# A change to a kernel

A Trainium2 kernel in raw Bass. Each change is traced through the code before it is run; then its result is given, and at the end why.

## The inputs

From the reference program:

~~~python
kernel_name = 'mk_conv_preact_d2_conv_nchw512_r4_0d3fc5'
~~~

The reference program's inputs, by name, type and shape:

~~~text
x: float32 [16, 128, 16, 16]
L0_conv_g_norm: float32 [128]
L0_conv_q_w1: float32 [128, 128]
L0_conv_q_dw: float32 [128, 1, 3, 3]
L0_conv_k_w1: float32 [128, 128]
L0_conv_k_dw: float32 [128, 1, 3, 3]
L0_conv_v_w1: float32 [128, 128]
L0_conv_v_dw: float32 [128, 1, 3, 3]
L0_conv_out_w: float32 [128, 128]
L0_conv_g_out: float32 [128]
L1_conv_w_qkv: float32 [384, 128]
L1_conv_w_dw: float32 [384, 1, 5, 5]
L1_conv_w_pw: float32 [384, 8, 1, 1]
L1_conv_w_proj: float32 [128, 256]
L1_conv_bn_gamma: float32 [128]
L1_conv_bn_beta: float32 [128]
L1_conv_bn_mean: float32 [128]
L1_conv_bn_var: float32 [128]
~~~

## The kernel

This version passes the check below. Parts that the changes do not touch are left out, as marked.

~~~python
from contextlib import ExitStack
import concourse.bass as bass
from concourse import mybir
F32 = mybir.dt.float32
F32R = mybir.dt.float32r
I32 = mybir.dt.int32
ALU = mybir.AluOpType
ACT = mybir.ActivationFunctionType
AX = mybir.AxisListType
P = 128
C = 128
B, HH, WW = 16, 16, 16
NPOS = HH * WW
PAIRS = B // 2
PC = 2 * NPOS
XL, XH = 4, 4
CG = 8
NG = 3 * C // CG
GT = C // CG
HD0 = 16
HD1 = 8
NH1 = C // HD1
K0, K1 = 3, 5
PITCH0 = WW + K0 // 2
PITCH1 = WW + K1 // 2
PAD = 16
FRONT1 = 11
TSLOTS = 4
EPS = 1e-5
ATT_EPS = 1e-15
RSQRT_MAGIC = 1597463007.0
NEWTON = 3
def conv_blocks_kernel(nc, x, g_norm, q_w1, q_dw, k_w1, k_dw, v_w1, v_dw, out_w, g_out,
                       w_qkv, w_dw, w_pw, w_proj, bn_gamma, bn_beta, bn_mean, bn_var, out):
    ctx = ExitStack()
    with ctx:
        def sb(name, shape, dt=F32):
            return ctx.enter_context(nc.sbuf_tensor(name, shape, dt))
        def sem(name):
            return ctx.enter_context(nc.semaphore(name))
        xin = sb("xin", [P, B * NPOS])
        half0 = xin[:, :].rearrange("p (i n) -> p i n", i=PAIRS)
        xres = sb("xres", [P, PAIRS, PC])
        cin = sb("cin", [P, NG, B * HH])
        cpos = sb("cpos", [P, 3, PAIRS, XL, C])
        tband = sb("tband", [P, TSLOTS, K1 * C])
        taps1 = sb("taps1", [P, NG * K1 * PITCH1])
        ring_v = sb("ring_v", [P, 2, 2, XL, C + 1])
        ctxm = sb("ctxm", [P, 2, 2, C + NH1])
        zflat = cpos[0:CG].rearrange("p t i x c -> p (t i x c)")
        Z1, W0 = 4096, 8704
        zrow0 = zflat[:, 0:2 * PAD + NG * K0 * PITCH0]
        zrow1 = zflat[:, Z1:Z1 + 2 * PAD + NG * K1 * PITCH1]
        w0t = sb("w0t", [P, 3 * C])
        owt = sb("owt", [P, C])
        w1t = sb("w1t", [P, 3 * C])
        wpt = sb("wpt", [P, 2, C])
        pw = sb("pw", [P, NG, CG])
        ident = sb("ident", [P, P])
        mean4 = sb("mean4", [P, P])
        mask16 = sb("mask16", [P, P])
        mask8 = sb("mask8", [P, P])
        mask_c = sb("mask_c", [P, CG])
        mask_b = sb("mask_b", [P, 2])
        vecs = sb("vecs", [P, 6])
        bn_inv = sb("bn_inv", [P, 1])
        bn_bias = sb("bn_bias", [P, 1])
        gstats = sb("gstats", [P, B, 6])
        gmv = sb("gmv", [P, B, 2])
        gtmp = sb("gtmp", [P, 3, B])
        newt = sb("newt", [P, 3, B])
        gn_s = sb("gn_s", [P, B])
        gn_b = sb("gn_b", [P, B])
        lstats = sb("lstats", [P, XL, 6])
        lmv = sb("lmv", [P, 2, XL, 2])
        lnt = sb("lnt", [P, 4, XL])
        ln_s = sb("ln_s", [P, 2, XL])
        ln_b = sb("ln_b", [P, 2, XL])
        kneg = sb("kneg", [P, B])
        ksum = sb("ksum", [P, B])
        krec = sb("krec", [P, B])
        qmax = sb("qmax", [P, PAIRS * XL])
        qsum = sb("qsum", [P, PAIRS * XL])
        den = sb("den", [P, 2, 2, 2, NH1])
        cflat = cpos[:, :, :, :, :].rearrange("p t i x c -> p (t i x c)")
        wst = [cflat[:, W0 + n * C:W0 + (n + 1) * C] for n in range(9)]
        wproj = cflat[:, W0 + 7 * C:W0 + 9 * C]
        pwst = cflat[:, W0 + 9 * C:W0 + 9 * C + 3 * CG].rearrange("p (t c) -> p t c", t=3)
        pwrep = cflat[:, W0 + 10 * C:W0 + 13 * C].rearrange("p (t x c) -> p t x c", t=3, x=WW)
        dwst0 = cflat[0:CG, W0 + 13 * C:W0 + 13 * C + NG * K0 * K0]
        dwst1 = cflat[0:CG, W0 + 17 * C:W0 + 17 * C + NG * K1 * K1]
        with nc.sbuf_tensor("rings", [P, 5, 2, PC], F32) as rings:
            ring_a, ring_b, ring_c, ring_d, ring_e = (rings[:, n] for n in range(5))
        band_parts = sb("band_parts", [P, TSLOTS, 2, K1 * C], F32R)
        with nc.sbuf_tensor("taps0", [P, NG * K0 * PITCH0], F32) as taps0:
            pass
        cin_parts = sb("cin_parts", [P, TSLOTS, 2, B * HH], F32R)
        bank = [ctx.enter_context(nc.psum_tensor(f"bank{n}", [P, 512], F32)) for n in range(8)]
        gn_sums = bank[3][:, 2 * C:4 * C], bank[7]
        s_x = [sem(f"x_quarter{n}_loaded") for n in range(4)]
        s_w0 = sem("block0_weights_loaded")
        s_w = sem("other_weights_loaded")
        s_dw = sem("taps_loaded")
        s_zero = sem("tap_rows_zeroed")
        s_z0 = sem("tap_rows0_ready")
        s_z1 = sem("tap_rows1_ready")
        s_t0 = sem("taps0_shifted")
        s_t1 = sem("taps1_shifted")
        s_pool = sem("pool_chain")
        s_ident = sem("identity_ready")
        s_const = sem("block_masks_ready")
        s_mask = sem("small_masks_ready")
        s_bnw = sem("bn_folded")
        s_wt = sem("weights_transposed")
        s_wte = sem("weights_out_of_psum")
        s_chain = sem("dve_chain")
        s_gnv = sem("gn_operand_ready")
        s_gnp = sem("gn_product_done")
        s_gn = sem("gn_ready")
        s_xp = sem("residual_ready")
        s_xg = sem("a_xg_ready")
        s_xgt = sem("a_xg_transposed")
        s_nrm_t = sem("a_normed_transposed")
        s_xn = sem("a_xn_ready")
        s_lmv = sem("ln_moments_ready")
        s_ln = sem("ln_ready")
        s_nrm = sem("normed_ready")
        s_qkv = sem("qkv_unit_done")
        s_cin = sem("conv_in_unit_ready")
        s_tb = sem("band_ready")
        s_hi = sem("high_parts_ready")
        s_lo = sem("low_parts_ready")
        s_grp = sem("conv_groups_done")
        s_ce = sem("conv_banks_free")
        s_qs = sem("a_q_shifted")
        s_qe = sem("a_q_exp")
        s_qn = sem("a_q_normed")
        s_kq = sem("a_kq_transposed")
        s_kn = sem("a_k_max_ready")
        s_ke = sem("a_k_exp_ready")
        s_qc = sem("a_q_channel_major")
        s_kt = sem("a_k_back_transposed")
        s_kp = sem("a_k_pos_major")
        s_vm = sem("a_v_masked")
        s_cx = sem("a_ctx_done")
        s_cm = sem("a_ctx_masked")
        s_o = sem("a_attn_done")
        s_th = sem("a_tanh_ready")
        s_sl = sem("a_silu_ready")
        s_pr = sem("a_proj_done")
        s_zt = sem("a_z_transposed")
        s_x1 = sem("x1_ready")
        s_xg1 = sem("b_xg_ready")
        s_q1 = sem("b_q_ready")
# ... lines 155 to 169 left out
        def tile(t, xl):
            return t[:, xl * P:(xl + 1) * P]
        def image(t, b):
            return t.rearrange("p (n y b) -> p n y b", b=2, y=HH)[:, :, :, b]
        def image3(t, b):
            return t.rearrange("p (l h y b) -> p l h y b", l=XL, h=XH, b=2)[:, :, :, :, b]
        def natural(t):
            return t.rearrange("p (y h l) -> p l h y", h=XH, l=XL)
        def head_q(h):
            return cpos[:, 0, :, :, h * HD0:(h + 1) * HD0].rearrange("p i x d -> p (i x) d")
# ... lines 180 to 197 left out
        def _(pool):
            g = nc.gpsimd
            links = [0]
            def link(ins):
                links[0] += 1
                ins.then_inc(s_pool, 1)
                pool.wait_ge(s_pool, links[0])
# ... lines 205 to 208 left out
            def block_diagonal(m, w):
                mw = m[:, :].rearrange("p (n w) -> p n w", w=w)
                link(g.affine_select(out=mw, in_=mw, compare_op=ALU.is_ge, fill=0.0, base=0,
                                     pattern=[[-w, P // w], [0, w]], channel_multiplier=1))
                return g.affine_select(out=mw, in_=mw, compare_op=ALU.is_ge, fill=0.0, base=w - 1,
                                       pattern=[[w, P // w], [0, w]], channel_multiplier=-1)
# ... lines 215 to 221 left out
            def layernorm(n):
# ... lines 223 to 230 left out
                for k in range(NEWTON):
                    link(g.tensor_tensor(out=t, in0=y, in1=y, op=ALU.mult))
                    link(g.tensor_tensor(out=t, in0=t, in1=w, op=ALU.mult))
                    link(g.tensor_scalar(t, t, -0.5, 1.5, ALU.mult, ALU.add))
                    if k == NEWTON - 1 and n >= 2:
                        pool.wait_ge(s_nrm, n - 1)
                    link(g.tensor_tensor(out=y if k < NEWTON - 1 else scale, in0=t, in1=y, op=ALU.mult))
# ... lines 238 to 251 left out
            def mask_v(i, ready):
                for b in range(2):
                    last = g.tensor_scalar(ring_v[:, i % 2, b, :, 0:C], cpos[:, 2, i], mask_b[:, b:b + 1], 1.0,
                                           ALU.mult, ALU.mult)
                last.then_inc(ready, 1)
# ... lines 257 to 283 left out
        def _(act):
            a = nc.scalar
            for n, w in enumerate((q_w1, k_w1, v_w1, out_w)):
                act.dma_start(wst[n], w).then_inc(s_w0, 16)
            act.dma_start(vecs[:, 0:1], g_norm.rearrange("(c a) -> c a", a=1)).then_inc(s_w0, 16)
            for t, w in enumerate((q_dw, k_dw, v_dw)):
                n = GT * K0 * K0
                act.dma_start(dwst0[:, t * n:(t + 1) * n].rearrange("c (g k) -> c g k", g=GT),
# ... lines 292 to 297 left out
            act.dma_start(pwst, w_pw.rearrange("(t p) c h w -> p t (c h w)", t=3)).then_inc(s_w, 16)
            for n, vec in enumerate((g_out, bn_gamma, bn_beta, bn_mean, bn_var)):
                act.dma_start(vecs[:, n + 1:n + 2], vec.rearrange("(c a) -> c a", a=1)).then_inc(s_w, 16)
            act.wait_ge(s_ident, 1)
# ... lines 302 to 306 left out
            def normed(n, src, dst):
                act.wait_ge(s_ln, n + 1)
                for xl in range(XL):
                    last = a.activation(tile(dst, xl), tile(src, xl), ACT.Identity,
                                        scale=ln_s[:, n % 2, xl:xl + 1], bias=ln_b[:, n % 2, xl:xl + 1])
                last.then_inc(s_nrm, 1)
            def xg(i):
                if i >= 2:
                    act.wait_ge(s_xgt, i - 1)
                for b in range(2):
                    n = 2 * i + b
                    last = a.activation(image3(ring_a[:, i % 2, :], b), natural(xin[:, n * NPOS:(n + 1) * NPOS]),
                                        ACT.Identity, scale=gn_s[:, n:n + 1], bias=gn_b[:, n:n + 1])
                last.then_inc(s_xg, 1)
            def front_normed(i):
                if i >= 2:
                    act.wait_ge(s_nrm_t, i - 1)
                normed(i, bank[i % 2][:, :], ring_b[:, i % 2, :])
            def xn(i):
                act.wait_ge(s_nrm_t, i + 1)
                if i >= 2:
                    act.wait_ge(s_qkv, 3 * (i - 1))
                a.copy(ring_c[:, i % 2, :], bank[2 + i % 2][:, :]).then_inc(s_xn, 1)
            act.wait_ge(s_gn, 1)
            xg(0)
            for step in range(PAIRS + 2):
                if 0 <= step - 2 < PAIRS:
                    xn(step - 2)
                if step + 1 < PAIRS:
                    if step + 1 == PAIRS // 2:
                        act.wait_ge(s_gn, 2)
                    xg(step + 1)
                if 0 <= step - 1 < PAIRS:
                    front_normed(step - 1)
            act.wait_ge(s_wt, 2)
            a.copy(w1t[:, :], bank[4][:, 0:3 * C])
            a.copy(pw[:, :, :].rearrange("p g c -> p (g c)"), bank[2][:, 0:3 * C])
            a.copy(wpt[:, :, :].rearrange("p t c -> p (t c)"), bank[3][:, 0:2 * C]).then_inc(s_wte, 1)
            for h in range(C // HD0):
                for b in range(2):
                    last = a.copy(image3(xres[:, h, :], b), natural(xin[:, (2 * h + b) * NPOS:(2 * h + b + 1) * NPOS]))
                last.then_inc(s_xp, 1)
                act.wait_ge(s_qs, h + 1)
                a.activation(head_q(h), head_q(h), ACT.Exp).then_inc(s_qe, 1)
            def k_exp(i):
                act.wait_ge(s_kn, i + 1)
                if i >= 2:
                    act.wait_ge(s_kt, i - 1)
                for b in range(2):
                    n = 2 * i + b
                    last = a.activation(image(ring_a[:, i % 2, :], b), image(bank[0][:, :], b), ACT.Exp,
                                        bias=kneg[:, n:n + 1], accum_out=ksum[:, n:n + 1])
                last.then_inc(s_ke, 1)
            def q_out(i):
                if i >= 2:
                    act.wait_ge(s_o, i - 1)
                a.copy(ring_b[:, i % 2, :], bank[1][:, :]).then_inc(s_qc, 1)
            def k_out(i):
                act.wait_ge(s_kt, i + 1)
                if i >= 2:
                    act.wait_ge(s_cx, i - 1)
                a.copy(ring_c[:, i % 2, :], bank[2][:, :]).then_inc(s_kp, 1)
            def tanh(i):
                act.wait_ge(s_o, i + 1)
                if i >= 2:
                    act.wait_ge(s_pr, i - 1)
                a.activation(ring_d[:, i % 2, :], bank[4][:, :], ACT.Tanh, scale=0.5).then_inc(s_th, 1)
            def z_normed(i):
                if i >= 2:
                    act.wait_ge(s_zt, i - 1)
                normed(PAIRS + i, bank[5 + i % 2][:, :], ring_e[:, i % 2, :])
            def xg1(i):
                act.wait_ge(s_gn, 3 + i // (PAIRS // 2))
                act.wait_ge(s_kt, PAIRS) if i < 2 else act.wait_ge(s_qkv, 3 * PAIRS + 3 * (i - 1))
                for b in range(2):
                    n = 2 * i + b
                    last = a.activation(image(ring_a[:, i % 2, :], b), image(xres[:, i, :], b),
                                        ACT.Identity, scale=gn_s[:, n:n + 1], bias=gn_b[:, n:n + 1])
                last.then_inc(s_xg1, 1)
            def front1(i):
                act.wait_ge(s_cin, 3 * PAIRS + 3 * i + 1)
                act.wait_ge(s_o, PAIRS) if i < 2 else act.wait_ge(s_qt1, i - 1)
                a.activation(ring_b[:, i % 2, :], bank[0][:, :], ACT.Relu).then_inc(s_q1, 1)
                act.wait_ge(s_cin, 3 * PAIRS + 3 * i + 2)
                act.wait_ge(s_cx, PAIRS) if i < 2 else act.wait_ge(s_kv, i - 1)
                a.activation(ring_c[:, i % 2, :], bank[1][:, :], ACT.Relu).then_inc(s_k1, 1)
                act.wait_ge(s_cin, 3 * PAIRS + 3 * i + 3)
                for b in range(2):
                    last = a.activation(ring_v[:, i % 2, b, :, 0:C],
                                        bank[2][:, :].rearrange("p (x c) -> p x c", x=XL),
                                        ACT.Copy, scale=mask_b[:, b:b + 1])
                last.then_inc(s_v1, 1)
            def q_out1(n):
                act.wait_ge(s_qt1, n + 1)
                act.wait_ge(s_pr, PAIRS) if n < 2 else act.wait_ge(s_num, n - 1)
                a.activation(ring_d[:, n % 2, :].rearrange("p (b n y) -> p b n y", b=2, y=HH),
                             bank[3][:, :].rearrange("p (n y b) -> p b n y", b=2, y=HH),
                             ACT.Copy if n < PAIRS else ACT.Relu).then_inc(s_qc1, 1)
            def half_out(i):
                act.wait_ge(s_ot, i + 1)
                a.copy(half0[:, i, :], bank[7][:, :]).then_inc(s_half, 1)
            for step in range(FRONT1 + PAIRS + 4):
                if 0 <= step - 3 < PAIRS:
                    tanh(step - 3)
                if 0 <= step - 1 < PAIRS:
                    q_out(step - 1)
                if 0 <= step - 5 < PAIRS:
                    z_normed(step - 5)
                if 0 <= step - 1 < PAIRS:
                    k_out(step - 1)
                if step < PAIRS:
                    k_exp(step)
                n = step - FRONT1
                if 0 <= n - 4 < PAIRS:
                    half_out(n - 4)
                if 0 <= n - 1 < PAIRS:
                    q_out1(n - 1)
                if 0 <= n + 1 < PAIRS and n + 1 != PAIRS // 2:
                    xg1(n + 1)
                if 0 <= n < PAIRS:
                    front1(n)
                if n + 1 == PAIRS // 2:
                    xg1(n + 1)
            act.wait_ge(s_num, PAIRS)
            act.wait_ge(s_ot, PAIRS)
            for g in range(NG):
                if g >= TSLOTS:
                    act.wait_ge(s_grp, NG + g + 1)
                a.copy(cin_parts[:, g % TSLOTS, 0, :], cin[:, g, :])
                act.wait_ge(s_tb, NG + g + 1)
                a.copy(band_parts[:, g % TSLOTS, 0, :], tband[:, g % TSLOTS, :]).then_inc(s_hi, 1)
            def k_relu(i):
                act.wait_ge(s_kv, PAIRS + i - 1)
                a.activation(ring_c[:, i % 2, :], cpos[:, 1, i].rearrange("p x c -> p (x c)"),
                             ACT.Relu).then_inc(s_k1, 1)
            def half1_out(i):
                act.wait_ge(s_ot, PAIRS + i + 1)
                if i >= 2:
                    act.wait_ge(s_fin, i - 1)
                a.copy(ring_a[:, i % 2, :], bank[7][:, :]).then_inc(s_half, 1)
            def y_out(i):
                act.wait_ge(s_y, i + 1)
                if i >= 2:
                    act.wait_ge(s_out[i % 2], 16 * (i // 2))
                for b in range(2):
                    last = a.copy(natural(ring_b[:, i % 2, b * NPOS:(b + 1) * NPOS]), image3(xres[:, i, :], b))
                last.then_inc(s_yp, 1)
            act.wait_ge(s_ce, 2 + NG)
            for step in range(PAIRS + 4):
                if 0 <= step - 4 < PAIRS:
                    y_out(step - 4)
                if 0 <= step - 2 < PAIRS:
                    half1_out(step - 2)
                if step < PAIRS:
                    k_relu(step)
                    q_out1(PAIRS + step)
        @block.vector
        def _(dve):
            v = nc.vector
            links = [0]
            def link(ins, meanwhile=None):
                links[0] += 1
                n = links[0]
                ins.then_inc(s_chain, 1)
                if meanwhile:
                    meanwhile.pop(0)()
                dve.wait_ge(s_chain, n)
            def rsqrt(dst, var, n, work=None):
                w, y, t = newt[:, 0, 0:n], newt[:, 1, 0:n], newt[:, 2, 0:n]
                link(v.tensor_scalar(w, var, EPS, None, ALU.add), work)
                link(v.tensor_scalar(y.bitcast(I32), w.bitcast(I32), -0.5, RSQRT_MAGIC, ALU.mult, ALU.add), work)
                for k in range(NEWTON):
                    link(v.tensor_tensor(t, y, y, ALU.mult), work)
                    link(v.scalar_tensor_tensor(out=t, in0=t, scalar=-0.5, in1=w, op0=ALU.mult, op1=ALU.mult), work)
                    link(v.scalar_tensor_tensor(out=y if k < NEWTON - 1 else dst, in0=t, scalar=1.5, in1=y,
                                                op0=ALU.add, op1=ALU.mult), work)
            def tap_rows():
                dve.wait_ge(s_dw, 16 * 4)
                for n, (zrow, st, ks, pitch, ready) in enumerate(((zrow0, dwst0, K0, PITCH0, s_z0),
                                                                  (zrow1, dwst1, K1, PITCH1, s_z1))):
                    dve.wait_ge(s_zero, n + 1)
                    rows = zrow[:, PAD:PAD + NG * ks * pitch].rearrange("c (r n) -> c r n", n=pitch)
                    v.tensor_copy(rows[:, :, 0:ks],
                                  st.rearrange("c (r k) -> c r k", k=ks)[:, :, ::-1]).then_inc(ready, 1)
            def small_masks():
                v.tensor_reduce(mask_c[:, :], ident[:, :].rearrange("p (j o) -> p o j", o=CG), op=ALU.add, axis=AX.X)
                link(v.tensor_reduce(mask_b[:, :], ident[:, :].rearrange("p (h y b) -> p b h y", h=XH, b=2),
                                     op=ALU.add, axis=AX.XY))
                for s in range(2):
                    for xl in range(XL):
                        last = v.tensor_copy(ring_v[:, s, :, xl, C], mask_b[:, :])
                last.then_inc(s_mask, 1)
            def fold_batchnorm():
                dve.wait_ge(s_w, 16 * 8)
                for t in range(3):
                    v.tensor_copy(pwrep[:, t], pwst[:, t, :].unsqueeze(1).broadcast_to([P, WW, CG]))
                rsqrt(bn_inv[:, :], vecs[:, 5:6], 1)
                link(v.tensor_tensor(bn_bias[:, :], bn_inv[:, :], vecs[:, 2:3], ALU.mult))
                v.tensor_scalar(wproj, wproj, bn_bias[:, :], None, ALU.mult).then_inc(s_bnw, 1)
                link(v.tensor_tensor(bn_inv[:, :], bn_bias[:, :], vecs[:, 4:5], ALU.mult))
                v.tensor_tensor(bn_bias[:, :], vecs[:, 3:4], bn_inv[:, :], ALU.subtract)
            def gn_aggregate(c, b0, n):
                for b in range(b0, b0 + n):
                    last = v.bn_aggr(gmv[:, b, :], gstats[:, b, :])
                last.then_inc(s_gnv, 1)
            def gn_variance(c, b0, n, ps):
                m, d = gtmp[:, 0, 0:n], gtmp[:, 1, 0:n]
                dve.wait_ge(s_gnp, 2 * c + 1)
                dve.wait_ge(s_gnv, 2 * c + 1)
                link(v.tensor_copy(m, ps[:, 0:n]))
                link(v.tensor_tensor(d, gmv[:, b0:b0 + n, 0], m, ALU.subtract))
                link(v.tensor_tensor(d, d, d, ALU.mult))
                v.tensor_tensor(gmv[:, b0:b0 + n, 1], gmv[:, b0:b0 + n, 1], d, ALU.add).then_inc(s_gnv, 1)
            def gn_scale(c, b0, n, ps):
                dve.wait_ge(s_gnp, 2 * c + 2)
                link(v.tensor_copy(gtmp[:, 2, 0:n], ps[:, B:B + n]))
                rsqrt(gn_s[:, b0:b0 + n], gtmp[:, 2, 0:n], n)
                v.scalar_tensor_tensor(out=gn_b[:, b0:b0 + n], in0=gtmp[:, 0, 0:n], scalar=-1.0,
                                       in1=gn_s[:, b0:b0 + n], op0=ALU.mult, op1=ALU.mult).then_inc(s_gn, 1)
            def moments(n, src, work):
                if n >= 1:
                    dve.wait_ge(s_lmv, n)
                for xl in range(XL):
                    last = v.bn_stats(lstats[:, xl, :], tile(src, xl))
                link(last, work)
                if n >= 2:
                    dve.wait_ge(s_ln, n - 1)
                for xl in range(XL):
                    last = v.bn_aggr(lmv[:, n % 2, xl, :], lstats[:, xl, :])
                last.then_inc(s_lmv, 1)
            def conv_in(t, i, ps):
                v.transpose(cin[:, t * GT:(t + 1) * GT, 32 * i:32 * i + 32],
                            ps[:, :].rearrange("p (x g c) -> p g x c", x=XL, c=CG)).then_inc(s_cin, 1)
            def x_stats(b0, b1):
                for b in range(b0, b1):
                    if b % 4 == 0:
                        dve.wait_ge(s_x[b // 4], 16)
                    last = v.bn_stats(gstats[:, b, :], xin[:, b * NPOS:(b + 1) * NPOS])
                return last
            link(x_stats(0, B // 2))
            gn_aggregate(0, 0, B // 2)
            gn_variance(0, 0, B // 2, bank[7])
            gn_scale(0, 0, B // 2, bank[7])
            x_stats(B // 2, 3 * B // 4)
            for step in range(PAIRS + 3):
                work = []
                if 0 <= step - 3 < PAIRS:
                    def unit(t, i=step - 3):
                        u = 3 * i + t
                        dve.wait_ge(s_qkv, u + 1)
                        conv_in(t, i, bank[4 + u % 4])
# ... lines 558 to 563 left out
                if step == 0:
                    link(x_stats(3 * B // 4, B))
                    gn_aggregate(1, B // 2, B // 2)
                if step == 1:
                    gn_variance(1, B // 2, B // 2, bank[7])
                if step == 2:
                    gn_scale(1, B // 2, B // 2, bank[7])
                if step == 3:
                    tap_rows()
# ... lines 573 to 577 left out
            def conv_out(n):
                dve.wait_ge(s_grp, TSLOTS + 2 * (n + 1))
                for j in range(2):
                    t, g = divmod((2 * n + j) % NG, GT)
                    last = v.transpose(cpos[:, t, :, :, g * CG:(g + 1) * CG],
                                       bank[n % 2][:, j * B * HH:(j + 1) * B * HH])
                last.then_inc(s_ce, 1)
            def over_head(t):
                return t[:, :].unsqueeze(2).broadcast_to([P, PAIRS * XL, HD0])
            def q_shift(h):
                dve.wait_ge(s_ce, 2 + h + 1)
                if h:
                    dve.wait_ge(s_qs, h)
                link(v.tensor_reduce(qmax[:, :], head_q(h), op=ALU.max, axis=AX.X))
                v.tensor_tensor(head_q(h), head_q(h), over_head(qmax), ALU.subtract).then_inc(s_qs, 1)
            def q_scale(h):
                dve.wait_ge(s_qe, h + 1)
                if h:
                    dve.wait_ge(s_qn, h)
                link(v.tensor_reduce(qsum[:, :], head_q(h), op=ALU.add, axis=AX.X))
                link(v.reciprocal(qsum[:, :], qsum[:, :]))
                v.tensor_tensor(head_q(h), head_q(h), over_head(qsum), ALU.mult).then_inc(s_qn, 1)
            dve.wait_ge(s_t0, 16 * WW)
            dve.wait_ge(s_t1, 16 * WW)
            heads = C // HD0
            for n in range(NG // 2):
                conv_out(n)
                if n >= 1 and (n - 1) % 2 == 0 and (n - 1) // 2 < heads:
                    q_shift((n - 1) // 2)
                if n >= 4 and n % 2 == 0 and (n - 4) // 2 < heads:
                    q_scale((n - 4) // 2)
            def k_max(i):
                dve.wait_ge(s_kq, i + 1)
                v.tensor_reduce(kneg[:, 2 * i:2 * i + 2],
                                bank[0][:, :].rearrange("p (n y b) -> p b n y", b=2, y=HH),
                                op=ALU.max, axis=AX.XY, negate=True).then_inc(s_kn, 1)
            def ctx_mask(i):
                dve.wait_ge(s_ke, i + 1)
                link(v.reciprocal(krec[:, 2 * i:2 * i + 2], ksum[:, 2 * i:2 * i + 2]))
                dve.wait_ge(s_cx, i + 1)
                if i >= 2:
                    dve.wait_ge(s_o, i - 1)
                for b in range(2):
                    last = v.scalar_tensor_tensor(
                        out=ctxm[:, i % 2, b, 0:C], in0=bank[3][:, b * C:(b + 1) * C],
                        scalar=krec[:, 2 * i + b:2 * i + b + 1], in1=mask16[:, :], op0=ALU.mult, op1=ALU.mult)
                last.then_inc(s_cm, 1)
            def silu(i):
                dve.wait_ge(s_th, i + 1)
                v.scalar_tensor_tensor(out=ring_d[:, i % 2, :], in0=ring_d[:, i % 2, :], scalar=1.0,
                                       in1=bank[4][:, :], op0=ALU.add, op1=ALU.mult).then_inc(s_sl, 1)
            def x1(i):
                dve.wait_ge(s_zt, i + 1)
                dve.wait_ge(s_xp, i + 1)
                v.scalar_tensor_tensor(out=xres[:, i, :], in0=bank[7][:, :], scalar=vecs[:, 1:2],
                                       in1=xres[:, i, :], op0=ALU.mult, op1=ALU.add).then_inc(s_x1, 1)
            def x1_stats(i):
                dve.wait_ge(s_x1, i + 1)
                for b in range(2):
                    last = v.bn_stats(gstats[:, 2 * i + b, :], image(xres[:, i, :], b))
                if i % (PAIRS // 2) == PAIRS // 2 - 1:
                    link(last)
                    gn_aggregate(2 + 2 * i // B, 2 * i + 2 - B // 2, B // 2)
            def kv_mask(n):
                dve.wait_ge(s_kv, n + 1)
                dve.wait_ge(s_o, PAIRS) if n < 2 else dve.wait_ge(s_num, n - 1)
                for b in range(2):
                    o = b * (C + 1)
                    v.tensor_tensor(ctxm[:, n % 2, b, 0:C], bank[4][:, o:o + C], mask8[:, :], ALU.mult)
                    last = v.tensor_scalar(ctxm[:, n % 2, b, C:C + NH1],
                                           mask8[:, :].rearrange("p (h d) -> p h d", d=HD1)[:, :, 0],
                                           bank[4][:, o + C:o + C + 1], None, ALU.mult)
                last.then_inc(s_kvm, 1)
            def attn_div(n):
                dve.wait_ge(s_num, n + 1)
                dve.wait_ge(s_zt, PAIRS) if n < 2 else dve.wait_ge(s_ot, n - 1)
                s = n % 2
                tiles = [bank[5 + b][:, 0:2 * (C + NH1)].rearrange("p (j c) -> p j c", j=2) for b in range(2)]
                for b in range(2):
                    last = v.tensor_scalar(den[:, s, b, :, :], tiles[b][:, :, C:C + NH1], ATT_EPS, None, ALU.add)
                link(last)
                dv = den[:, s, :, :, :].rearrange("p b j h -> p (b j h)")
                link(v.reciprocal(dv, dv))
                for b in range(2):
                    last = v.tensor_tensor(
                        ring_e[:, s, 2 * b * C:2 * (b + 1) * C].rearrange("p (j h d) -> p j h d", j=2, d=HD1),
                        tiles[b][:, :, 0:C].rearrange("p j (h d) -> p j h d", d=HD1),
                        den[:, s, b, :, :].unsqueeze(3).broadcast_to([P, 2, NH1, HD1]), ALU.mult)
                last.then_inc(s_div, 1)
            for step in range(FRONT1 + PAIRS + 3):
                work = []
                n = step - FRONT1
                if 0 <= step - 6 < PAIRS:
                    work.append(lambda: x1(step - 6))
                if step == FRONT1 - 1:
                    gn_variance(2, 0, B // 2, gn_sums[0])
                if n == PAIRS // 2 - 1:
                    gn_variance(3, B // 2, B // 2, gn_sums[1])
                if 0 <= step - 4 < PAIRS:
                    dve.wait_ge(s_pr, step - 4 + 1)
                    moments(PAIRS + step - 4, bank[5 + step % 2][:, :], work)
                for left in work:
                    left()
                if 0 <= step - 3 < PAIRS:
                    silu(step - 3)
                if 0 <= step - 2 < PAIRS:
                    ctx_mask(step - 2)
                if 0 <= step - 6 < PAIRS:
                    x1_stats(step - 6)
                if step < PAIRS:
                    k_max(step)
                if 0 <= n - 3 < PAIRS:
                    attn_div(n - 3)
                if 0 <= n - 2 < PAIRS:
                    kv_mask(n - 2)
                if step == FRONT1 - 1:
                    gn_scale(2, 0, B // 2, gn_sums[0])
                if n == PAIRS // 2 - 1:
                    gn_scale(3, B // 2, B // 2, gn_sums[1])
                if 0 <= n < PAIRS:
                    for t in range(3):
                        dve.wait_ge(s_qkv, 3 * PAIRS + 3 * n + t + 1)
                        conv_in(t, n, bank[t])
            def low_parts(g):
                if g >= TSLOTS:
                    dve.wait_ge(s_grp, NG + g + 1)
                dve.wait_ge(s_hi, g + 1)
                for part, whole in ((cin_parts, cin[:, g, :]), (band_parts, tband[:, g % TSLOTS, :])):
                    last = v.tensor_tensor(part[:, g % TSLOTS, 1, :], whole,
                                           part[:, g % TSLOTS, 0, :].bitcast(F32), ALU.subtract)
                last.then_inc(s_lo, 1)
            dve.sem_inc(s_lo, TSLOTS)
            for g in range(3):
                low_parts(g)
            for n in range(NG // 2, NG):
                for g in (2 * (n - NG // 2) + 3, 2 * (n - NG // 2) + 4):
                    if g < NG:
                        low_parts(g)
                conv_out(n)
            def y(i):
                dve.wait_ge(s_fin, i + 1)
                for b in range(2):
                    r = image(xres[:, i, :], b)
                    last = v.scalar_tensor_tensor(
                        out=r, in0=bank[2][:, b * NPOS:(b + 1) * NPOS].rearrange("p (n y) -> p n y", y=HH),
                        scalar=bn_bias[:, :], in1=r, op0=ALU.add, op1=ALU.add)
                last.then_inc(s_y, 1)
            for step in range(PAIRS + 3):
                if 0 <= step - 3 < PAIRS:
                    y(step - 3)
                if 0 <= step - 1 < PAIRS:
                    attn_div(PAIRS + step - 1)
                if step < PAIRS:
                    kv_mask(PAIRS + step)
        @block.tensor
        def _(pe):
            t_ = nc.tensor
            def transposes(dst, src):
                for xl in range(XL):
                    last = t_.transpose(tile(dst, xl), src(xl), ident[:, :])
                return last
            def product(dst, stationary, moving, start=True, stop=True):
                return t_.matmul(dst, stationary, moving, start=start, stop=stop, skip_group_check=True)
            def gn_mean(c, k, b0, n, ps):
                pe.wait_ge(s_gnv, 2 * c + k + 1)
                product(ps[:, B * k:B * k + n], mean4[:, :], gmv[:, b0:b0 + n, k]).then_inc(s_gnp, 1)
            pe.wait_ge(s_const, 1)
            for k in range(2):
                gn_mean(0, k, 0, B // 2, bank[7])
            pe.wait_ge(s_ident, 1)
            pe.wait_ge(s_w0, 16 * 5)
# ... lines 749 to 752 left out
            for step in range(PAIRS + 3):
# ... lines 754 to 765 left out
                if 0 <= step - 3 < PAIRS:
                    i = step - 3
                    pe.wait_ge(s_xn, i + 1)
                    for t in range(3):
# ... lines 770 to 772 left out
                        if u == 3:
                            pe.wait_ge(s_gn, 2)
                        for xl in range(XL):
                            last = product(tile(bank[4 + u % 4], xl), tile(ring_c[:, i % 2, :], xl),
                                           w0t[:, t * C:(t + 1) * C])
                        last.then_inc(s_qkv, 1)
                if step == 1:
                    gn_mean(1, 0, B // 2, B // 2, bank[7])
                if step == 2:
                    gn_mean(1, 1, B // 2, B // 2, bank[7])
            pe.wait_ge(s_xn, PAIRS)
            pe.wait_ge(s_bnw, 1)
# ... lines 785 to 813 left out
            def conv_in_parts():
                order = [K1 // 2] + [k for k in range(K1) if k != K1 // 2]
                with pe.Fori(0, NG // TSLOTS) as it:
                    for j in range(TSLOTS):
# ... lines 818 to 820 left out
                        for q_band, q_in in ((0, 0), (0, 1), (1, 0)):
# ... lines 822 to 826 left out
                            for k in order:
                                dy = k - K1 // 2
                                lo, hi = max(0, -dy), min(HH, HH - dy)
                                last = product(dst[:, :, 2 * lo:2 * hi],
                                               band_parts[:, j, q_band, k * C:(k + 1) * C],
                                               src[:, :, 2 * (lo + dy):2 * (hi + dy)],
                                               start=(q_band, q_in, k) == (0, 0, K1 // 2),
                                               stop=q_band == 1 and k == order[-1])
                        last.then_inc(s_grp, 1)
            def kq_transpose(i):
                if i == 0:
                    pe.wait_ge(s_ce, 2 + NG // 2)
                    pe.wait_ge(s_qn, C // HD0)
                else:
                    pe.wait_ge(s_ke, i)
                    pe.wait_ge(s_qc, i)
                transposes(bank[0], lambda xl: cpos[:, 1, i, xl])
                transposes(bank[1], lambda xl: cpos[:, 0, i, xl]).then_inc(s_kq, 1)
            def k_back(i):
                pe.wait_ge(s_ke, i + 1)
                if i >= 1:
                    pe.wait_ge(s_kp, i)
                transposes(bank[2], lambda xl: tile(ring_a[:, i % 2, :], xl)).then_inc(s_kt, 1)
            def context(i):
                pe.wait_ge(s_kp, i + 1)
                pe.wait_ge(s_vm, i + 1)
                if i >= 1:
                    pe.wait_ge(s_cm, i)
                for xl in range(XL):
                    last = product(bank[3][:, 0:2 * C], tile(ring_c[:, i % 2, :], xl), ring_v[:, i % 2, :, xl, 0:C],
                                   start=xl == 0, stop=xl == XL - 1)
                last.then_inc(s_cx, 1)
            def attend(i):
                pe.wait_ge(s_cm, i + 1)
                pe.wait_ge(s_qc, i + 1)
                if i >= 1:
                    pe.wait_ge(s_sl, i)
                for b in range(2):
                    last = product(image(bank[4][:, :], b), ctxm[:, i % 2, b, 0:C], image(ring_b[:, i % 2, :], b))
                last.then_inc(s_o, 1)
            def project(i):
                pe.wait_ge(s_sl, i + 1)
                if i >= 2:
                    pe.wait_ge(s_nrm, PAIRS + i - 1)
                for xl in range(XL):
                    last = product(tile(bank[5 + i % 2], xl), tile(ring_d[:, i % 2, :], xl), owt[:, :])
                last.then_inc(s_pr, 1)
            def z_transpose(i):
                pe.wait_ge(s_nrm, PAIRS + i + 1)
                if i >= 1:
                    pe.wait_ge(s_x1, i)
                transposes(bank[7], lambda xl: tile(ring_e[:, i % 2, :], xl)).then_inc(s_zt, 1)
            pe.wait_ge(s_wte, 2)
            def qkv1(i):
                pe.wait_ge(s_xg1, i + 1)
                w = w1t[:, :].rearrange("p (h t e) -> p t h e", t=3, e=HD1)
                for t, (free, free0) in enumerate(((s_q1, s_qc), (s_k1, s_kp), (s_v1, s_kp))):
                    if i == 0:
                        pe.wait_ge(s_ke, PAIRS)
                        pe.wait_ge(free0, PAIRS)
                    else:
                        pe.wait_ge(free, i)
                    for xl in range(XL):
                        last = product(tile(bank[t], xl), tile(ring_a[:, i % 2, :], xl), w[:, t])
                    last.then_inc(s_qkv, 1)
            def q_transpose1(n, src):
                if n == 0:
                    pe.wait_ge(s_cm, PAIRS)
                    pe.wait_ge(s_gn, 3)
                else:
                    pe.wait_ge(s_qc1, n)
                transposes(bank[3], src).then_inc(s_qt1, 1)
            def kv_product(n):
                pe.wait_ge(s_k1, n + 1)
                pe.wait_ge(s_v1, n + 1)
                if n == 0:
                    pe.wait_ge(s_sl, PAIRS)
                else:
                    pe.wait_ge(s_kvm, n)
                for xl in range(XL):
                    last = product(bank[4][:, 0:2 * (C + 1)], tile(ring_c[:, n % 2, :], xl), ring_v[:, n % 2, :, xl, :],
                                   start=xl == 0, stop=xl == XL - 1)
                last.then_inc(s_kv, 1)
            def attend1(n):
                pe.wait_ge(s_kvm, n + 1)
                pe.wait_ge(s_qc1, n + 1)
                if n == 0:
                    pe.wait_ge(s_nrm, 2 * PAIRS)
                else:
                    pe.wait_ge(s_div, n)
                for b in range(2):
                    for j in range(2):
                        last = product(bank[5 + b][:, j * (C + NH1):(j + 1) * (C + NH1)],
                                       tile(ring_d[:, n % 2, :], 2 * b + j), ctxm[:, n % 2, b, :])
                last.then_inc(s_num, 1)
            def o_transpose(n):
                pe.wait_ge(s_div, n + 1)
                if n == 0:
                    pe.wait_ge(s_gn, 4)
                else:
                    pe.wait_ge(s_half, n)
                transposes(bank[7], lambda xl: tile(ring_e[:, n % 2, :], xl)).then_inc(s_ot, 1)
            for step in range(FRONT1 + PAIRS + 4):
                n = step - FRONT1
                if step == FRONT1 - 1:
                    gn_mean(2, 0, 0, B // 2, gn_sums[0])
                if n == PAIRS // 2 - 1:
                    pe.wait_ge(s_x1, PAIRS)
                    gn_mean(3, 0, B // 2, B // 2, gn_sums[1])
                if 0 <= step - 6 < PAIRS:
                    z_transpose(step - 6)
                if 0 <= step - 4 < PAIRS:
                    project(step - 4)
                if 0 <= step - 3 < PAIRS:
                    attend(step - 3)
                if 0 <= step - 2 < PAIRS:
                    context(step - 2)
                if 0 <= step - 1 < PAIRS:
                    k_back(step - 1)
                if step < PAIRS:
                    kq_transpose(step)
                if step == FRONT1 - 1:
                    gn_mean(2, 1, 0, B // 2, gn_sums[0])
                if 0 <= n - 4 < PAIRS:
                    o_transpose(n - 4)
                if 0 <= n - 3 < PAIRS:
                    attend1(n - 3)
                if 0 <= n - 2 < PAIRS:
                    kv_product(n - 2)
                if n == PAIRS // 2 - 1:
                    gn_mean(3, 1, B // 2, B // 2, gn_sums[1])
                if 0 <= n - 1 < PAIRS:
                    pe.wait_ge(s_q1, n)
                    q_transpose1(n - 1, lambda xl: tile(ring_b[:, (n - 1) % 2, :], xl))
                if 0 <= n < PAIRS:
                    qkv1(n)
            pe.wait_ge(s_v1, PAIRS)
            conv_in_parts()
            def final(i):
                pe.wait_ge(s_half, PAIRS + i + 1)
                if i >= 1:
                    pe.wait_ge(s_y, i)
                product(bank[2][:, :], wpt[:, 0, :], half0[:, i, :], stop=False)
                product(bank[2][:, :], wpt[:, 1, :], ring_a[:, i % 2, :], start=False).then_inc(s_fin, 1)
            pe.wait_ge(s_ce, 2 + NG)
            for step in range(PAIRS + 3):
                if 0 <= step - 3 < PAIRS:
                    final(step - 3)
                if 0 <= step - 2 < PAIRS:
                    o_transpose(PAIRS + step - 2)
                if 0 <= step - 1 < PAIRS:
                    attend1(PAIRS + step - 1)
                if step < PAIRS:
                    q_transpose1(PAIRS + step, lambda xl: cpos[:, 0, step, xl])
                    kv_product(PAIRS + step)
_INS = ["x", "L0_conv_g_norm", "L0_conv_q_w1", "L0_conv_q_dw", "L0_conv_k_w1", "L0_conv_k_dw", "L0_conv_v_w1",
        "L0_conv_v_dw", "L0_conv_out_w", "L0_conv_g_out", "L1_conv_w_qkv", "L1_conv_w_dw", "L1_conv_w_pw",
        "L1_conv_w_proj", "L1_conv_bn_gamma", "L1_conv_bn_beta", "L1_conv_bn_mean", "L1_conv_bn_var"]
def kernel(**inputs):
    import numpy as _np
    import concourse.bacc as _bacc
    from concourse import mybir as _mybir
    from concourse.bass_utils import run_bass_kernel_spmd as _run
    nc = _bacc.Bacc("TRN2", target_bir_lowering=False, num_devices=1)
    arrays, args = {}, []
    for name in _INS:
        a = _np.ascontiguousarray(inputs[name])
        arrays[f"in_{name}_dram"] = a
        args.append(nc.dram_tensor(f"in_{name}_dram", a.shape, _mybir.dt.from_np(a.dtype), kind="ExternalInput").ap())
    shape = inputs["x"].shape
    args.append(nc.dram_tensor("out_dram", shape, _mybir.dt.float32, kind="ExternalOutput").ap())
    conv_blocks_kernel(nc, *args)
    r = _run(nc, [arrays], core_ids=[0])
    return r.results[0]["out_dram"]
~~~

## The check

Each version is built for the chip and then run in the instruction-level simulator with its race detector on. The run must end, and the outputs must be finite and agree with the reference within bounds. A version can fail by a data race, a semaphore race, a deadlock, NaN or inf, wrong values, a read of memory that it has not written, or a refusal by the build. The simulator fills memory that was never written with NaN and refuses most reads of bytes that still belong to an earlier tile. The race detector takes semaphore waits and drains, with what follows from them, as order. Queue order serves between TensorE's matmuls and transposes, except in the row-tile case below; on another engine it does not order a compute instruction's write after an earlier compute instruction's read, whatever the distance. It also counts as data races, when nothing orders them, two engines on one PSUM bank and 32-partition quadrant, reads included; two matmuls from different row tiles of one tiling mode into one bank and quadrant; and two Pool instructions in which different Q7 cores both read or both write the same 16 partitions, the cores being counted from each operand's start partition. A wait on an engine's compute instruction covers its earlier compute instructions. Most reads of SBUF or PSUM bytes last written under another tensor's name are refused, padding included.

## Change 1, to the kernel above

~~~diff
--- before.py
+++ after.py
@@ -25,6 +25,7 @@
 PITCH1 = WW + K1 // 2
 PAD = 16
 FRONT1 = 11
+GN1 = ((0, 2, 8), (2, 5, 11), (5, 8, 14))
 TSLOTS = 4
 EPS = 1e-5
 ATT_EPS = 1e-15
@@ -96,7 +97,7 @@
             pass
         cin_parts = sb("cin_parts", [P, TSLOTS, 2, B * HH], F32R)
         bank = [ctx.enter_context(nc.psum_tensor(f"bank{n}", [P, 512], F32)) for n in range(8)]
-        gn_sums = bank[3][:, 2 * C:4 * C], bank[7]
+        gn_sums = bank[3][:, 3 * C:4 * C], bank[4][:, 3 * C:4 * C], bank[4][:, 3 * C:4 * C]
         s_x = [sem(f"x_quarter{n}_loaded") for n in range(4)]
         s_w0 = sem("block0_weights_loaded")
         s_w = sem("other_weights_loaded")
@@ -376,7 +377,7 @@
                     act.wait_ge(s_zt, i - 1)
                 normed(PAIRS + i, bank[5 + i % 2][:, :], ring_e[:, i % 2, :])
             def xg1(i):
-                act.wait_ge(s_gn, 3 + i // (PAIRS // 2))
+                act.wait_ge(s_gn, 3 + [i < i1 for i0, i1, _ in GN1].index(True))
                 act.wait_ge(s_kt, PAIRS) if i < 2 else act.wait_ge(s_qkv, 3 * PAIRS + 3 * (i - 1))
                 for b in range(2):
                     n = 2 * i + b
@@ -421,11 +422,9 @@
                     half_out(n - 4)
                 if 0 <= n - 1 < PAIRS:
                     q_out1(n - 1)
-                if 0 <= n + 1 < PAIRS and n + 1 != PAIRS // 2:
-                    xg1(n + 1)
                 if 0 <= n < PAIRS:
                     front1(n)
-                if n + 1 == PAIRS // 2:
+                if 0 <= n + 1 < PAIRS:
                     xg1(n + 1)
             act.wait_ge(s_num, PAIRS)
             act.wait_ge(s_ot, PAIRS)
@@ -635,9 +634,10 @@
                 dve.wait_ge(s_x1, i + 1)
                 for b in range(2):
                     last = v.bn_stats(gstats[:, 2 * i + b, :], image(xres[:, i, :], b))
-                if i % (PAIRS // 2) == PAIRS // 2 - 1:
-                    link(last)
-                    gn_aggregate(2 + 2 * i // B, 2 * i + 2 - B // 2, B // 2)
+                for c, (i0, i1, _) in enumerate(GN1):
+                    if i == i1 - 1:
+                        link(last)
+                        gn_aggregate(2 + c, 2 * i0, 2 * (i1 - i0))
             def kv_mask(n):
                 dve.wait_ge(s_kv, n + 1)
                 dve.wait_ge(s_o, PAIRS) if n < 2 else dve.wait_ge(s_num, n - 1)
@@ -669,10 +669,6 @@
                 n = step - FRONT1
                 if 0 <= step - 6 < PAIRS:
                     work.append(lambda: x1(step - 6))
-                if step == FRONT1 - 1:
-                    gn_variance(2, 0, B // 2, gn_sums[0])
-                if n == PAIRS // 2 - 1:
-                    gn_variance(3, B // 2, B // 2, gn_sums[1])
                 if 0 <= step - 4 < PAIRS:
                     dve.wait_ge(s_pr, step - 4 + 1)
                     moments(PAIRS + step - 4, bank[5 + step % 2][:, :], work)
@@ -690,10 +686,11 @@
                     attn_div(n - 3)
                 if 0 <= n - 2 < PAIRS:
                     kv_mask(n - 2)
-                if step == FRONT1 - 1:
-                    gn_scale(2, 0, B // 2, gn_sums[0])
-                if n == PAIRS // 2 - 1:
-                    gn_scale(3, B // 2, B // 2, gn_sums[1])
+                for c, (i0, i1, at) in enumerate(GN1):
+                    if step == at:
+                        gn_variance(2 + c, 2 * i0, 2 * (i1 - i0), gn_sums[c])
+                    if step == at + 1:
+                        gn_scale(2 + c, 2 * i0, 2 * (i1 - i0), gn_sums[c])
                 if 0 <= n < PAIRS:
                     for t in range(3):
                         dve.wait_ge(s_qkv, 3 * PAIRS + 3 * n + t + 1)
@@ -922,17 +919,15 @@
             def o_transpose(n):
                 pe.wait_ge(s_div, n + 1)
                 if n == 0:
-                    pe.wait_ge(s_gn, 4)
+                    pe.wait_ge(s_x1, PAIRS)
                 else:
                     pe.wait_ge(s_half, n)
                 transposes(bank[7], lambda xl: tile(ring_e[:, n % 2, :], xl)).then_inc(s_ot, 1)
             for step in range(FRONT1 + PAIRS + 4):
                 n = step - FRONT1
-                if step == FRONT1 - 1:
-                    gn_mean(2, 0, 0, B // 2, gn_sums[0])
-                if n == PAIRS // 2 - 1:
-                    pe.wait_ge(s_x1, PAIRS)
-                    gn_mean(3, 0, B // 2, B // 2, gn_sums[1])
+                for c, (i0, i1, at) in enumerate(GN1):
+                    if step == at + 1:
+                        gn_mean(2 + c, 1, 2 * i0, 2 * (i1 - i0), gn_sums[c])
                 if 0 <= step - 6 < PAIRS:
                     z_transpose(step - 6)
                 if 0 <= step - 4 < PAIRS:
@@ -945,16 +940,17 @@
                     k_back(step - 1)
                 if step < PAIRS:
                     kq_transpose(step)
-                if step == FRONT1 - 1:
-                    gn_mean(2, 1, 0, B // 2, gn_sums[0])
+                for c, (i0, i1, at) in enumerate(GN1):
+                    if step == at:
+                        if c:
+                            pe.wait_ge(s_sl, PAIRS)
+                        gn_mean(2 + c, 0, 2 * i0, 2 * (i1 - i0), gn_sums[c])
                 if 0 <= n - 4 < PAIRS:
                     o_transpose(n - 4)
                 if 0 <= n - 3 < PAIRS:
                     attend1(n - 3)
                 if 0 <= n - 2 < PAIRS:
                     kv_product(n - 2)
-                if n == PAIRS // 2 - 1:
-                    gn_mean(3, 1, B // 2, B // 2, gn_sums[1])
                 if 0 <= n - 1 < PAIRS:
                     pe.wait_ge(s_q1, n)
                     q_transpose1(n - 1, lambda xl: tile(ring_b[:, (n - 1) % 2, :], xl))
~~~

### Trace

1. The diff, hunk by hunk.
- `GN1` adds three groups (i0, i1, at): pairs 0-1 at step 8, pairs 2-4 at step 11, pairs 5-7 at step 14; c = 2, 3, 4.
- `gn_sums` becomes columns 384:512 of bank[3], bank[4], bank[4].
- `xg1(i)` waits `s_gn` 3 for i = 0, 1; 4 for i = 2..4; 5 for i = 5..7.
- ACT loop: `xg1(n + 1)` always follows `front1(n)`.
- `x1_stats(i)`: `gn_aggregate` at i = 1, 4, 7 with (b0, n) = (0, 4), (4, 6), (10, 6).
- DVE loop: old `gn_variance` and `gn_scale` removed; `gn_variance` at steps 8, 11, 14, `gn_scale` at 9, 12, 15, both after `kv_mask`.
- `o_transpose(0)` waits `s_x1` 8 in place of `s_gn` 4.
- PE loop: `gn_mean` k=1 at the top of steps 9, 12, 15; k=0 after `kq_transpose` at steps 8, 11, 14, with `s_sl` 8 for the later two groups; old calls removed.

2. Counts and shapes. After c = 0, 1: `s_gnv` = 4, `s_gnp` = 4, `s_gn` = 2. `x1_stats(i)` runs at DVE step i+6, so aggregates fall at steps 7, 10, 13. `s_gnv` on DVE: 5 (step 7), 6 (8), 7 (10), 8 (11), 9 (13), 10 (14). `gn_mean` waits 2c+k+1: 5, 6, 7, 8, 9, 10, which matches. `s_gnp` on PE: 5 (step 8), 6 (9), 7 (11), 8 (12), 9 (14), 10 (15); `gn_variance` waits 5, 7, 9 and `gn_scale` 6, 8, 10. `s_gn` reaches 3, 4, 5 at DVE steps 9, 12, 15. Columns used are 384..389 and 400..405 at most, inside the 128-column slice; n ≤ 6 fits `gtmp` and `newt`. The arithmetic agrees throughout.

3. Group c=2, k=0, on bank[3]. Which other accesses touch bank[3] near step 8? PE runs `context(step - 2)`, writing `bank[3][:, 0:2 * C]`; DVE runs `ctx_mask(step - 2)`, reading `bank[3][:, b * C:(b + 1) * C]`. The Trainium skill, "PSUM — Partial Sum Buffer", states that two engines on one bank and quadrant collide even at disjoint columns, and the check counts this as a race. All these operands span 128 partitions.
PE step 8 in order: `z_transpose(2)`, `project(4)`, `attend(5)`, `context(6)`, `k_back(7)`, then `gn_mean(2, 0, ...)`. `context(6)` ends with `then_inc(s_cx, 1)`, so `s_cx` = 7. DVE `ctx_mask(6)` has `dve.wait_ge(s_cx, i + 1)` = 7 and then reads bank[3]. PE continues: `k_back(7)` waits `s_ke` 8 and `s_kp` 7, both from ACT; `gn_mean(2, 0)` waits only `s_gnv` 5 and writes `bank[3][:, 384:388]`.

4. Does anything order that matmul against the reads of `ctx_mask(6)`? `s_gnv` 5 came from `gn_aggregate` at DVE step 7, before `ctx_mask(6)` in step 8. The last `s_cm` wait on PE is 6, in `attend(5)` and `context(6)`, which covers `ctx_mask(5)` only. Through ACT: `s_ke` 8 comes from `k_exp(7)`, which waits `s_kn` 8 (`k_max(7)`, DVE step 7) and `s_kt` 6; `s_kp` 7 comes from `k_out(6)` at ACT step 7, which waits `s_kt` 7 and `s_cx` 5. Neither can follow `ctx_mask(6)`. In the other direction, `ctx_mask(6)` waits `s_ke` 7, `s_cx` 7 and `s_o` 5, none later than `context(6)` on PE; the DVE wait for `s_gnp` 5 sits in `gn_variance`, after `ctx_mask(6)` in the same step. Earlier in DVE step 8: `x1(2)` waits `s_zt` 3, `moments` waits `s_pr` 5, `silu(5)` waits `s_th` 6; all trace back to PE work before `context(6)` or to ACT work that needs nothing after it. The `if c:` guard skips any extra wait for this group. The PE write and the DVE read of bank[3] are unordered in both directions: a PSUM bank conflict, by happens-before on every schedule.

5. Group c=2, k=1, top of PE step 9. It waits `s_gnv` 6, from the last op of `gn_variance(2)`, which covers `ctx_mask(6)` and the copy of `ps[:, 0:n]`. Next on bank[3], `context(7)` is a PE write, in queue order. DVE `ctx_mask(7)` waits `s_cx` 8, and `gn_scale(2)` waits `s_gnp` 6. The next PE writer, `q_transpose1(0)` at step 12, keeps `s_cm` 8 and `s_gn` 3. This part is closed.

6. Group c=3 on bank[4]. PE step 11: `gn_mean(3, 0)` waits `s_sl` 8, the end of `silu(7)`, which waited `s_th` 8, so both readers of the last `attend` are done. DVE copies at step 11 after `s_gnp` 7. k=1 at PE step 12 waits `s_gnv` 8. `gn_scale(3)` reads columns 400..405 at DVE step 12. The next PE writer is `kv_product(0)` at step 13, waiting `s_k1` 1, `s_v1` 1, `s_sl` 8. Is the read covered? PE step 12 ends with `qkv1(1)`, whose waits (`s_xg1` 2, `s_q1`/`s_k1`/`s_v1` 1) lead to `front1(0)` and `conv_in` at DVE step 11. PE step 13 before `kv_product(0)` holds no other call: `z_transpose`, `project` and `attend` have finished. `s_gn` 4 is awaited only by `xg1(2)`, which PE meets in `qkv1(2)`, after `kv_product(0)`. The `gn_scale(3)` read and the `kv_product(0)` write are also unordered.

7. Group c=4 on bank[4]. PE step 14 runs `gn_mean(4, 0)` before `attend1(0)`, with waits `s_sl` 8 and `s_gnv` 9. `s_gnv` 9 comes from `x1_stats(7)` at DVE step 13, ahead of `kv_mask(0)` in that step, which reads bank[4]. `qkv1(2)` in PE step 13 waited for `front1(1)`, hence DVE step 12 only. `s_kvm` 1 is first awaited in `attend1(0)`, after the write. A third conflict, later than the first.

8. `o_transpose(0)` on bank[7]: the last reader is `x1(7)`, and `s_x1` 8 covers it; bank[7] no longer holds group sums in this loop.

9. Deadlock up to the first finding. PE step 8 needs `s_gnv` 5 from DVE step 7, whose waits reach PE step 7 and ACT step 7 at most (`s_zt` 2, `s_pr` 4, `s_cx` 6, `s_kq` 8). DVE step 8 needs PE step 8 only; PE step 9 needs `s_gnv` 6 from DVE step 8. No cycle forms there. Later, `xg1(5)` at ACT step 15 needs DVE step 15 `gn_scale(4)`, which needs the top of PE step 15, which needs DVE step 14: also free of cycles.

10. Rewrites of `gmv`, `gn_s`, `gn_b`: the groups use disjoint columns 0:4, 4:10, 10:16, and `link(last)` precedes each aggregate. `gtmp[:, 0]` is rewritten by the next `gn_variance` after `link` waits that cover earlier DVE ops. Nothing new arises before step 8. Lines of conv, conv_in_parts and layernorm are left out and decide none of the above.

11. Weighing. The operands are the same kinds of fp32 matmul and copy within one bank, so the build should accept them, and no hang precedes step 8. The first fault met is the `gn_mean(2, 0)` matmul into bank[3] against the `ctx_mask(6)` reads of the same bank, with no semaphore path either way. The bank[4] conflicts at steps 13 and 14 rank behind it. The forecast is a data race on a PSUM bank.

Verdict before the run: it fails with a data race (chance of passing: 3 in 100).

### Result

The version failed with a data race.

~~~text
PsumBankConflict: PSUM bank conflict (core 0): DVE READ(bank3) and the earlier PE WRITE(bank3) both use PSUM bank 3, partitions 0-31, and nothing orders them: the earlier instruction is PE instruction #489 and engine DVE is only synchronized with PE instructions through #484.
Prior Instruction I-3719 :  PE Matmult wait:S[gn_operand_ready]>=5 out=[dt.float32@bank3_set+384:[[512, 128], [1, 4]]] in=[dt.float32@gmv_set:[[32, 128], [2, 4]], dt.float32@mean4_set:[[128, 128], [1, 128]]] start_tensor_calc=True stop_tensor_calc=True tile_size=(128, 128) tile_position=(0, 0)  update:S[gn_product_done]++1
Current Instruction I-2354 : DVE TensorScalarPtr wait:S[a_attn_done]>=5 out=[dt.float32@ctxm_set:[[576, 128], [1, 128]]] in=[dt.float32@bank3_set:[[512, 128], [1, 128]], dt.float32@krec_set+12:[[16, 128], [1, 1]], dt.float32@mask16_set:[[128, 128], [1, 128]]] op0=AluOpType.mult reverse0=False op1=AluOpType.mult reverse1=False apply_transpose=False is_tensor_scalar_addr=False is_scalar_tensor_tensor=True is_tensor_tensor_scan=False negate_second_output=False 
~~~

## Trying a fix

Steps 3 and 4 found it: PE #489 is `gn_mean(2, 0)` (`gn_product_done`, +384, width 4), and DVE's `krec` +12 and `a_attn_done` 5 mark `ctx_mask(6)`. PE needs `s_cm` 7 first. Bank[4] likewise needs `s_kvm` 1, and `s_gn` before `kv_product(0)` and `kv_product(3)`.

~~~diff
--- before.py
+++ after.py
@@ -899,6 +899,9 @@
                 if n == 0:
                     pe.wait_ge(s_sl, PAIRS)
+                    pe.wait_ge(s_gn, 4)
                 else:
                     pe.wait_ge(s_kvm, n)
+                if n == 3:
+                    pe.wait_ge(s_gn, 5)
                 for xl in range(XL):
                     last = product(bank[4][:, 0:2 * (C + 1)], tile(ring_c[:, n % 2, :], xl), ring_v[:, n % 2, :, xl, :],
@@ -943,6 +946,5 @@
                 for c, (i0, i1, at) in enumerate(GN1):
                     if step == at:
-                        if c:
-                            pe.wait_ge(s_sl, PAIRS)
+                        pe.wait_ge(*((s_cm, PAIRS - 1), (s_sl, PAIRS), (s_kvm, 1))[c])
                         gn_mean(2 + c, 0, 2 * i0, 2 * (i1 - i0), gn_sums[c])
                 if 0 <= n - 4 < PAIRS:
~~~

Each first group product now follows the last DVE read of its bank: `ctx_mask(6)`, `silu(7)`, `kv_mask(0)`. `kv_product(0)` and `kv_product(3)` follow the `gn_scale` reads of steps 12 and 15. The new risk is a deadlock, but each awaited DVE operation needs only earlier PE calls: `context(6)`, `kv_product(0)`, or the products heading steps 12 and 15. Left-out lines could still hide an ordering that the old waits supplied, so a modest doubt remains. Chance of passing: 88 in 100.

The patched version passed the check.

The run confirms that no detected race or deadlock is left, on the simulator and not on a chip. The patch cures the fault and keeps all three groups; the product no longer overlaps `ctx_mask(6)`. No hunk ran alone, so none is proven singly. For the first group `gn_sums` was another place to mend it: after the `s_ke` 8 that `k_back(7)` awaits, bank[0] is unused until `qkv1(0)`, which follows `s_gn` 3 through `xg1(0)`. The forecast's list after "needs only earlier PE calls" is incomplete: `ctx_mask(6)` also follows ACT's `tanh(5)`, and `gn_scale(4)` also follows `attend1(1)` and `kv_product(2)`. These need only PE calls ahead of the new waits, so no cycle forms.

## Why change 1 failed

The rule comes from the Trainium skill, "PSUM — Partial Sum Buffer": two engines on one bank and quadrant collide even at disjoint columns. The original kernel also kept these sums in bank[3], but its `s_gnv` 5 came from `x1_stats(3)`, after `ctx_mask(7)`, the last such read.

A chip would be harmed whenever the two accesses overlap in time: the skill gives status 1004 and mostly wrong read data (not run).

The trace in hindsight. Step 4 decided it. Step 6 is false in "PE step 13 before `kv_product(0)` holds no other call": `z_transpose(7)` runs there (13 − 6 = 7), waiting `s_nrm` 16 and `s_x1` 7. `s_x1` 7 comes from `x1(6)`, ahead of `gn_scale(3)` in DVE step 12, and `z_normed(7)` opens ACT step 12, so the conflict of step 6 likely stands (not run). Step 6 also calls `xg1(2)` the only waiter of `s_gn` 4; `xg1(3)` and `xg1(4)` wait for it too, but later, so nothing changes. Step 7 stops short: `gn_scale(4)` reads bank[4] at DVE step 15, after `kv_mask(2)`, and `kv_product(3)` writes it at PE step 16, when PE has awaited nothing of that DVE step past `s_kvm` 3, so this pair was likely open as well (not run alone); the patched version waits `s_gn` 5 there. Step 9's "DVE step 8 needs PE step 8 only" leaves out `silu(5)`, which waits `s_th` 6 from `tanh(5)` in ACT step 8; that `tanh(5)` waits only `s_o` 6 and `s_pr` 4, so no cycle follows. Step 4 omitted the `s_ln` wait in `moments`, fed by the partly left-out `layernorm`; the message's #484 shows it gave DVE no later order with PE. The first result also confirms that the build accepted the kernel and no hang came first.

To carry over. When a small matmul is moved to an earlier step in spare columns of a PSUM bank that a pipeline still cycles through, check every DVE or ACT access to that bank and quadrant, read or write: a wait must put it before the matmul or after it. Disjoint columns give no protection within a bank and quadrant.
